# A change to a kernel

A Trainium2 kernel in raw Bass. Each change is traced through the code before it is run; then its result is given, and at the end why.

## The inputs

From the reference program:

~~~python
kernel_name = 'mk_gnn_resnorm_d4_gnn_r64_1907f9'
~~~

The reference program's inputs, by name, type and shape:

~~~text
x: float32 [100000, 128]
src: int32 [25000]
dst: int32 [25000]
edge_attr_128: float32 [25000, 128]
edge_weight: float32 [25000]
L0_gnn_W1: float32 [384, 128]
L0_gnn_b1: float32 [128]
L0_gnn_W2: float32 [128, 128]
L0_gnn_b2: float32 [128]
L0_gnn_U1: float32 [256, 128]
L0_gnn_ub1: float32 [128]
L0_gnn_U2: float32 [128, 128]
L0_gnn_ub2: float32 [128]
L0_gnn_ln_w: float32 [128]
L0_gnn_ln_b: float32 [128]
L1_gnn_W1_l: float32 [128, 128]
L1_gnn_b1: float32 [128]
L1_gnn_W1_r: float32 [128, 128]
L1_gnn_W2_l: float32 [128, 128]
L1_gnn_b2: float32 [128]
L1_gnn_W2_r: float32 [128, 128]
L2_gnn_W1: float32 [128, 128]
L2_gnn_b1: float32 [128]
L2_gnn_W2: float32 [128, 128]
L2_gnn_b2: float32 [128]
L3_gnn_kernel: float32 [128, 128]
L3_gnn_kernel1: float32 [128, 128]
L3_gnn_kernel2: float32 [128, 128]
L3_gnn_gamma: float32 [128]
L3_gnn_beta: float32 [128]
~~~

## The kernel

This version passes the check below. Parts that the changes do not touch are left out, as marked.

~~~python
from contextlib import ExitStack
import concourse.bass as bass
from concourse import mybir
ALU = mybir.AluOpType
ACT = mybir.ActivationFunctionType
AX = mybir.AxisListType
F32 = mybir.dt.float32
I32 = mybir.dt.int32
BF16 = mybir.dt.bfloat16
P = 128
D = 128
J = 4
# ... lines 13 to 20 left out
class Steps:
    def __init__(self, lanes, kind, names, unit=1):
        self.names, self.unit, self.lanes, self.kind = names, unit, lanes, kind
        self.base = [lane.reached[kind] for lane in lanes]
        self.sem = [lane.sems[kind] for lane in lanes]
    def done(self, name, i, b):
        n = len(self.names) * self.unit
        return self.sem[b], self.base[b] + (self.names.index(name) + 1) * self.unit + i * n
    def all(self, i, b):
        return self.done(self.names[-1], i, b)
    def close(self, b, iters):
        self.lanes[b].reached[self.kind] += iters * len(self.names) * self.unit
class Stream:
    def __init__(self, lanes, groups, chain, run, steps):
        self.slots, self.groups, self.chain, self.run, self.steps = len(lanes), groups, chain, run, steps
# ... lines 36 to 55 left out
        for back, s, b, step in table:
# ... lines 57 to 67 left out
def rows(t, j):
# ... lines 69 to 75 left out
def build(nc, x, src, dst, edge_attr, edge_weight, w, out):
    N = x.shape[0]
    E = src.shape[0]
    EG = -(-E // GR)
# ... lines 80 to 91 left out
    with ctx:
        k = K()
        def sb(name, shape, dt=F32):
            return ctx.enter_context(nc.sbuf_tensor(name, shape, dt))
        def sem(name):
            return ctx.enter_context(nc.semaphore(name))
# ... lines 98 to 123 left out
        lanes = [Lane(sem, n) for n in range(14)]
# ... lines 125 to 146 left out
        before = sb("before", [P, P])
        iota_bin = sb("iota_bin", [P, LO_CHUNKS])
        earlier = sb("earlier", [P, J, GR], BF16)
        eps = sb("eps", [P, 1])
# ... lines 151 to 174 left out
        with (
            nc.sbuf_tensor("fill", [1, 2 * P], I32) as fill,
            nc.sbuf_tensor("fill_weight", [1, P], F32) as fill_weight,
            nc.sbuf_tensor("nothing", [P, SLOTOF // P], I32) as nothing,
            nc.sbuf_tensor("bias_in", [3, 3, D], F32) as bias_in,
            nc.sbuf_tensor("bias_tmp", [3, 4, D], F32) as bias_tmp,
            nc.sbuf_tensor("bias_hi", [3, D], BF16) as bias_hi,
            nc.sbuf_tensor("centred", [P, D], F32) as centred,
            nc.sbuf_tensor("row_mean", [P, 1], F32) as row_mean,
            nc.Block() as block,
        ):
# ... lines 186 to 205 left out
            def _(dve):
# ... lines 207 to 221 left out
                for name in ("sage_b2", "gcn_b2"):
                    bias = bias_in[:, list(bias_rows).index(name), :]
# ... lines 224 to 242 left out
            def _(sp):
# ... lines 244 to 247 left out
                for j in range(J):
                    sp.dma_start(ln_w[:, j * D:(j + 1) * D], w["ln_w"].partition_broadcast(P)).then_inc(weights_in, 16)
                    sp.dma_start(ln_b[:, j * D:(j + 1) * D], w["ln_b"].partition_broadcast(P)).then_inc(weights_in, 16)
                for n, name in enumerate(bias_rows):
                    sp.dma_start(bias_in[:, n, :], w["rows"][name].partition_broadcast(3)).then_inc(weights_in, 16)
# ... lines 253 to 271 left out
        with ExitStack() as part:
            def tile(name, dt=F32, width=GR):
                return part.enter_context(nc.sbuf_tensor(name, [EG, width], dt))
# ... lines 275 to 286 left out
            sums = part.enter_context(nc.sbuf_tensor("sums", [1, EG], F32))
# ... lines 288 to 320 left out
            def _(act):
                act.wait_ge(sqrt_in, 1)
                nc.scalar.activation(tmp2[:], tmp[:], ACT.Sqrt).then_inc(act_line, 1)
            @block.vector
            def _(dve):
# ... lines 326 to 339 left out
                for n, (v, m, last) in enumerate(scans):
# ... lines 341 to 344 left out
                    if last:
                        link(dve, nc.vector.tensor_tensor_scan(sums[:], tail_rows[0:1, 1, :], tail_rows[0:1, 0, :], 0.0,
                                                               ALU.mult, ALU.add))
                        nc.vector.tensor_copy(carry[0:1, 1:EG], sums[0:1, 0:EG - 1]).then_inc(carry_row, 1)
                    else:
                        link(dve, nc.vector.tensor_tensor_scan(sums[0:1, ::-1], tail_rows[0:1, 1, ::-1],
                                                               tail_rows[0:1, 0, ::-1], 0.0, ALU.mult, ALU.add))
                        nc.vector.tensor_copy(carry[0:1, 0:EG - 1], sums[0:1, 1:EG]).then_inc(carry_row, 1)
# ... lines 353 to 384 left out
        def scatter(pool, target, idx, rows_in, j, s, limit=None):
# ... lines 386 to 388 left out
        def tiles(part, name, slots, *names, shape=(GR,), dt=F32):
            return [[part.enter_context(nc.sbuf_tensor(f"{name}_{n}{b}", [P, *shape], dt)) for b in range(slots)]
# ... lines 391 to 426 left out
        def norm_rows(target, source, moments, inv):
            for j in range(J):
                ins = nc.vector.tensor_scalar(rows(target, j), rows(source, j), moments[:, j, 0:1], inv[:, j:j + 1],
                                              ALU.subtract, ALU.mult)
            return ins
        def scale_rows(target, source, by):
            return nc.vector.tensor_tensor(target[:].rearrange("p (j f) -> p j f", j=J),
                                           source[:].rearrange("p (j f) -> p j f", j=J),
                                           by[:].unsqueeze(2).to_broadcast([P, J, D]), ALU.mult)
        def act_scale_rows(target, source, by):
            for j in range(J):
                ins = nc.scalar.activation(rows(target, j), rows(source, j), ACT.Copy, scale=by[:, j:j + 1])
            return ins
        def row_squares(squares, source, sums):
            for j in range(J):
                ins = nc.scalar.activation(rows(squares, j), rows(source, j), ACT.Square, accum_out=sums[:, j:j + 1])
# ... lines 443 to 450 stand in the diff
                def _(sp):
                    run_turns(sp, "sp", streams)
                    for s in streams:
                        for b in range(s.slots):
# ... lines 455 to 534 left out
            DV = Steps(lanes, "dve_done", [f"count{c}" for c in range(chunks)])
# ... lines 536 to 551 left out
        def bin_bases(n, chunks):
            with ExitStack() as part:
                sums = part.enter_context(nc.sbuf_tensor(f"bin_sums{n}", [P, chunks, EG], F32))
# ... lines 555 to 559 left out
                def _(dve):
# ... lines 561 to 569 left out
                    nc.vector.tensor_copy(totals[:], sums[:, :, EG - 1]).then_inc(totals_ready, 1)
# ... lines 571 to 579 left out
        def rank_stream(part, lanes, n, chunks, bank):
# ... lines 581 to 588 left out
            DV = Steps(lanes, "dve_done", [f"hot{c}" for c in range(chunks)] + [f"inner{j}" for j in range(J)] + ["rank"])
# ... lines 590 to 634 left out
            chain = [("sp", "load", 4)] + [("dve", f"hot{c}", 0.55) for c in range(chunks)]
# ... lines 636 to 639 left out
        def chain_stream(part, lanes, banks, dense):
            slots = len(lanes)
            name = "dense" if dense else "chain"
            xr, xT, hT, z, xb, x1, x2 = tiles(part, name, slots, "xr", "xT", "hT", "z", "xb", "x1", "x2")
            stats, = tiles(part, name, slots, "stats", shape=(J, 6))
            moments, = tiles(part, name, slots, "moments", shape=(J, 2))
            root, root4, sums, inv_sq, keep, keep_sq, var4 = tiles(part, name, slots, "root", "root4", "sums", "inv_sq", "keep",
                                                                   "keep_sq", "var4", shape=(J,))
            idx, = tiles(part, name, slots, "idx", shape=(J,), dt=I32)
            if dense:
                h1 = h2 = None
                squares = xT
            else:
                h1, h2, sq = tiles(part, name, slots, "h1", "h2", "sq")
                squares = sq
            x3 = z if not dense else x1
            to_table = [] if dense else ["h1_rows"]
# ... lines 657 to 669 stand in the diff
            LD = Steps(lanes, "loaded", ["x"], 16)
            ST = Steps(lanes, "stored", ["out"] if dense else ["x1", "h1", "x2", "h2", "x3"], 16)
            rows_in = LD if dense else GA
            def last_group(k, b):
                return dense and isinstance(k, int) and k * slots + b == DG - 1
# ... lines 675 to 705 left out
            def pool_part(pool, step, k, b):
                if step == "gather":
                    wait_alone(pool, *IX.all(k, b))
                    for j in range(J):
                        gather(pool, rows(xr[b], j), idx[b], x, j, GA.sem[b])
# ... lines 711 to 713 left out
                elif step == "ln0_w":
                    pool.wait_ge(*DV.done("ln0_norm", k, b))
                    nc.gpsimd.tensor_tensor(z[b][:], z[b][:], ln_w[:], ALU.mult).then_inc(PO.sem[b], 1)
                elif step == "ln0_x":
                    pool.wait_ge(*PO.done("ln0_w", k, b))
                    nc.gpsimd.tensor_tensor(z[b][:], z[b][:], xb[b][:], ALU.add).then_inc(PO.sem[b], 1)
            def pe_part(pe, step, k, b):
# ... lines 721 to 724 left out
                elif step == "upd_h":
                    pe.wait_ge(*AC.done("xT", k, b))
                    ins = features(bank, (W["upd_x"], xT[b]))
                elif step == "upd_o":
                    pe.wait_ge(*AC.done("upd_h", k, b))
                    ins = nodes(bank, "upd_b2", (W["upd_out"], hT[b]))
                elif step == "x1T":
                    pe.wait_ge(*DV.done("ln1_norm", k, b))
                    ins = to_cols(bank, x1[b])
                elif step == "sage_h":
                    pe.wait_ge(*AC.done("x1T", k, b))
                    ins = features(bank, (W["sage1_r"], xT[b]))
                elif step == "h1_rows":
                    pe.wait_ge(*AC.done("sage_h", k, b))
                    ins = to_rows(bank, hT[b])
                elif step == "sage_o":
                    pe.wait_ge(*AC.done("sage_h" if dense else "h1_rows", k, b))
                    ins = nodes(bank, "sage_b2", (W["sage2_r"], hT[b]))
                elif step == "x2T":
                    pe.wait_ge(*DV.done("ln2_norm", k, b))
                    ins = to_cols(bank, x2[b])
                elif step == "gcn_h":
                    pe.wait_ge(*AC.done("x2T", k, b))
                    ins = features(bank, (W["gcn1"], xT[b]))
                elif step == "h2_rows":
                    pe.wait_ge(*AC.done("gcn_h", k, b))
                    ins = to_rows(bank, hT[b])
                elif step == "gcn_o":
                    pe.wait_ge(*AC.done("gcn_h" if dense else "h2_rows", k, b))
                    ins = nodes(bank, "gcn_b2", (W["gcn2"], hT[b]))
                elif step == "sums":
                    pe.wait_ge(*DV.done("ln3_norm", k, b))
                    ins = feature_sums(bank, x3[b], keep[b], squares[b], keep_sq[b])
                ins.then_inc(PE.sem[b], 1)
            def act_part(act, step, k, b):
                bank = banks[b]
                if step in ("xT", "x1T", "x2T"):
                    act.wait_ge(*PE.done(step, k, b))
                    ins = nc.scalar.activation(xT[b][:], bank[:], ACT.Copy)
                elif step in ("upd_h", "sage_h", "gcn_h"):
                    act.wait_ge(*PE.done(step, k, b))
                    bias = colb[{"upd_h": "upd_b1", "sage_h": "sage_b1", "gcn_h": "gcn_b1"}[step]]
                    ins = nc.scalar.activation(hT[b][:], bank[:], ACT.Relu, bias=bias[:])
# ... lines 768 to 787 stand in the diff
                if step == "keep":
                    dve.wait_ge(*IX.all(k, b))
                    if last_group(k, b):
                        ins = nc.vector.tensor_scalar(keep[b][:], idx[b][:], 0.0, last_group_keep[:], ALU.is_lt, ALU.mult)
                    else:
                        ins = nc.vector.tensor_scalar(keep[b][:], idx[b][:], 0.0, None, ALU.is_lt)
                elif step in ("z0", "z2", "z3"):
                    made, residual = {"z0": ("upd_o", xr), "z2": ("sage_o", x1), "z3": ("gcn_o", x2)}[step]
                    dve.wait_ge(*PE.done(made, k, b))
                    ins = nc.vector.tensor_tensor(z[b][:], banks[b][:], residual[b][:], ALU.add)
                elif step in ("ln0_stats", "ln1_stats"):
                    dve.wait_ge(*(DV.done("z0", k, b) if step == "ln0_stats" else PO.done("ln0_x", k, b)))
                    ins = row_stats(stats[b], z[b])
# ... lines 801 to 825 stand in the diff
                    ins = nc.vector.tensor_tensor(bn_part[b][:], bn_part[b][:], banks[b][:, 0:2], ALU.add)
                ins.then_inc(DV.sem[b], 1)
            chain = [("sp", "load", 2.55)]
# ... lines 829 to 850 stand in the diff
                          (PE, AC, DV, PO, ST, IX, rows_in))
        def message_stream(part, lanes, banks):
            slots = len(lanes)
            sr, tr, er, sT, tT, eT, agg, xb, mask = tiles(part, "msg", slots, "sr", "tr", "er", "sT", "tT", "eT", "agg",
                                                          "xb", "mask")
            s_idx, t_idx = tiles(part, "msg", slots, "s_idx", "t_idx", shape=(J,), dt=I32)
            stats, = tiles(part, "msg", slots, "stats", shape=(J, 6))
            moments, = tiles(part, "msg", slots, "moments", shape=(J, 2))
# ... lines 859 to 867 stand in the diff
            GA = Steps(lanes, "gathered", [f"{n}{j}" for n in "st" for j in range(J)], 16)
            ST = Steps(lanes, "stored", ["x1"], 16)
            start_sums((agg,))
            def free(sp, k, b):
                wait_alone(sp, *ST.all(k, b))
            def sp_part(sp, step, k, b):
# ... lines 874 to 886 left out
                elif step == "store":
                    wait_alone(sp, *DV.done("ln1_norm", k, b))
                    sp.dma_start(dram_rows(table[X1], row), x1[b][:]).then_inc(ST.sem[b], 16)
            def pool_part(pool, step, k, b):
                if step == "gather":
                    wait_alone(pool, *IX.all(k, b))
                    for j in range(J):
                        gather(pool, rows(sr[b], j), s_idx[b], x, j, GA.sem[b])
                    for j in range(J):
                        gather(pool, rows(tr[b], j), t_idx[b], x, j, GA.sem[b])
# ... lines 897 to 899 left out
            def pe_part(pe, step, k, b):
# ... lines 901 to 904 left out
                elif step == "tT":
                    pe.wait_ge(*AC.done("sT", k, b))
                    ins = to_cols(bank, tr[b])
                elif step == "eT":
                    pe.wait_ge(*LD.all(k, b))
                    pe.wait_ge(*AC.done("tT", k, b))
                    ins = to_cols(bank, er[b])
                elif step == "msg_h":
                    pe.wait_ge(*AC.done("eT", k, b))
                    ins = features(bank, (W["msg_src"], sT[b]), (W["msg_dst"], tT[b]), (W["msg_edge"], eT[b]))
                elif step == "msg":
                    pe.wait_ge(*AC.done("msg_h", k, b))
                    ins = features(bank, (W["msg_out"], sT[b]))
                elif step == "upd_h":
                    pe.wait_ge(*DV.done("agg", k, b))
                    ins = features(bank, (W["upd_x"], tT[b]), (W["upd_agg"], agg[b]))
                elif step == "upd_o":
                    pe.wait_ge(*AC.done("upd_h", k, b))
# ... lines 923 to 931 stand in the diff
                    "sT": (sT, ACT.Copy, None), "tT": (tT, ACT.Copy, None), "eT": (eT, ACT.Copy, None),
                    "msg_h": (sT, ACT.Relu, "msg_b1"), "msg": (eT, ACT.Identity, "msg_b2"),
                    "upd_h": (sT, ACT.Relu, "upd_b1")}[step]
                more = {"bias": colb[bias][:]} if bias else {}
                nc.scalar.activation(target[b][:], banks[b][:], func, **more).then_inc(AC.sem[b], 1)
            def dve_part(dve, step, k, b):
                if step == "agg":
                    dve.wait_ge(*LD.all(k, b))
                    dve.wait_ge(*AC.done("msg", k, b))
                    carried(dve, DV, "agg", k, b, slots)
                    ins = nc.vector.tensor_tensor_scan(agg[b][:], mask[b][:], eT[b][:], agg[b - 1][:, GR - 1:GR],
                                                       ALU.mult, ALU.add)
                elif step == "z0":
                    dve.wait_ge(*PE.done("upd_o", k, b))
                    ins = nc.vector.tensor_tensor(z[b][:], banks[b][:], tr[b][:], ALU.add)
                elif step in ("ln0_stats", "ln1_stats"):
                    dve.wait_ge(*DV.done("z0" if step == "ln0_stats" else "ln0_x", k, b))
                    ins = row_stats(stats[b], z[b])
# ... lines 950 to 960 stand in the diff
                    ins = nc.vector.tensor_tensor(z[b][:], z[b][:], ln_w[:], ALU.mult)
                elif step == "ln0_x":
                    dve.wait_ge(*DV.done("ln0_w", k, b))
                    dve.wait_ge(*PO.done("xb", k, b))
                    ins = nc.vector.tensor_tensor(z[b][:], z[b][:], xb[b][:], ALU.add)
                ins.then_inc(DV.sem[b], 1)
            chain = [("sp", "load", 3), ("pool", "gather", 11), ("pool", "xb", .2), ("pe", "sT", .5), ("act", "sT", .7),
                     ("pe", "tT", .5), ("act", "tT", .7), ("pe", "eT", .5), ("act", "eT", .7), ("pe", "msg_h", 3),
# ... lines 969 to 977 stand in the diff
            slots = len(lanes)
            name = f"edge{stage}"
            gcn = stage >= 3
            hidden = stage in (1, 3)
            sr, tr, agg, v = tiles(part, name, slots, "sr", "tr", "agg", "v")
            tT = tiles(part, name, slots, "tT")[0] if stage != 3 else None
            yT, y = (sr, tr) if hidden else (None, v)
            mask, scale = tiles(part, name, slots, "mask", "scale")
            weight = tiles(part, name, slots, "weight")[0] if gcn else None
            res = tiles(part, name, slots, "res")[0] if not hidden else None
            dis_col, end_col, root, root4, sums, inv_sq, end_sq, var4 = tiles(
                part, name, slots, "dis_col", "end_col", "root", "root4", "sums", "inv_sq", "end_sq", "var4", shape=(J,))
            s_idx, o_idx = tiles(part, name, slots, "s_idx", "o_idx", shape=(J,), dt=I32)
            source = {1: X1, 2: H1, 3: X2S, 4: H2S}[stage]
# ... lines 992 to 1004 stand in the diff
            GA = Steps(lanes, "gathered", [f"s{j}" for j in range(J)], 16)
            ST = Steps(lanes, "stored", {1: ["h1"], 2: ["x2", "x2s"], 3: ["h2s"], 4: ["x3"]}[stage], 16)
            SC = Steps(lanes, "scattered", [f"out{j}" for j in range(J)], 16) if stage == 4 else None
            start_sums((agg,))
            def free(sp, k, b):
                wait_alone(sp, *ST.all(k, b))
                if stage == 4:
                    wait_alone(sp, *SC.all(k, b))
                    wait_alone(sp, *DV.all(k, b))
            def sp_part(sp, step, k, b):
# ... lines 1015 to 1017 left out
                if step == "load":
# ... lines 1019 to 1025 left out
                    sp.dma_start(scale[b][:], row_of_group(DIS if gcn else INV)).then_inc(LD.sem[b], 16)
# ... lines 1027 to 1036 left out
                elif step == "store":
                    if hidden:
                        wait_alone(sp, *AC.done("rows", k, b))
                        sp.dma_start(dram_rows(table[H1 if stage == 1 else H2S], row), y[b][:]).then_inc(ST.sem[b], 16)
                    elif stage == 2:
                        wait_alone(sp, *AC.done("by_dis", k, b))
                        sp.dma_start(dram_rows(x2_plain, row), y[b][:]).then_inc(ST.sem[b], 16)
                        sp.dma_start(dram_rows(table[X2S], row), sr[b][:]).then_inc(ST.sem[b], 16)
                    else:
                        wait_alone(sp, *DV.done("norm", k, b))
                        sp.dma_start(dram_rows(table[X3], row), y[b][:]).then_inc(ST.sem[b], 16)
            def pool_part(pool, step, k, b):
                if step == "gather":
                    wait_alone(pool, *IX.all(k, b))
                    for j in range(J):
                        gather(pool, rows(sr[b], j), s_idx[b], table[source], j, GA.sem[b])
                elif step == "scatter":
                    wait_alone(pool, *AC.done("out", k, b))
                    for j in range(J):
                        scatter(pool, out, o_idx[b], rows(sr[b], j), j, SC.sem[b], limit=N - 1)
            def pe_part(pe, step, k, b):
# ... lines 1058 to 1061 left out
                elif step == "tT":
                    pe.wait_ge(*LD.all(k, b))
                    pe.wait_ge(*DV.done("weighted" if gcn else "agg", k, b))
                    ins = to_cols(bank, tr[b])
                elif step in ("h", "o"):
                    pe.wait_ge(*DV.done("scaled" if gcn else "mean", k, b))
                    if not gcn:
                        pe.wait_ge(*AC.done("tT", k, b))
# ... lines 1070 to 1083 left out
                elif step == "sums":
                    pe.wait_ge(*DV.done("norm", k, b))
                    ins = feature_sums(bank, y[b], end_col[b], squares[b], end_sq[b])
                ins.then_inc(PE.sem[b], 1)
            def act_part(act, step, k, b):
                if step in ("tT", "h", "rows"):
                    act.wait_ge(*PE.done(step, k, b))
                    if step == "tT":
                        ins = nc.scalar.activation(tT[b][:], banks[b][:], ACT.Copy)
                    elif step == "h":
                        ins = nc.scalar.activation(yT[b][:], banks[b][:], ACT.Relu,
                                                   bias=colb["gcn_b1" if gcn else "sage_b1"][:])
                    else:
                        ins = nc.scalar.activation(y[b][:], banks[b][:], ACT.Copy)
# ... lines 1098 to 1114 stand in the diff
                if step == "weighted":
                    dve.wait_ge(*LD.all(k, b))
                    dve.wait_ge(*PE.done("sT", k, b))
                    ins = nc.vector.tensor_tensor(v[b][:], banks[b][:], weight[b][:], ALU.mult)
                elif step == "agg":
                    if gcn:
                        dve.wait_ge(*DV.done("weighted", k, b))
                    else:
                        dve.wait_ge(*LD.all(k, b))
                        dve.wait_ge(*PE.done("sT", k, b))
                    carried(dve, DV, "agg", k, b, slots)
                    ins = nc.vector.tensor_tensor_scan(agg[b][:], mask[b][:], (v[b] if gcn else banks[b])[:],
                                                       agg[b - 1][:, GR - 1:GR], ALU.mult, ALU.add)
                elif step == "self":
                    dve.wait_ge(*DV.done("agg", k, b))
                    dve.wait_ge(*PE.done("tT", k, b))
                    ins = nc.vector.tensor_tensor(v[b][:], banks[b][:], agg[b][:], ALU.add)
                elif step == "scaled":
                    dve.wait_ge(*DV.done("self", k, b))
                    ins = nc.vector.tensor_tensor(v[b][:], v[b][:], scale[b][:], ALU.mult)
                elif step == "mean":
                    dve.wait_ge(*DV.done("agg", k, b))
                    ins = nc.vector.tensor_tensor(v[b][:], agg[b][:], scale[b][:], ALU.mult)
                elif step == "h_scaled":
                    dve.wait_ge(*AC.done("h", k, b))
                    ins = nc.vector.tensor_tensor(yT[b][:], yT[b][:], scale[b][:], ALU.mult)
# ... lines 1141 to 1159 stand in the diff
                    ins = nc.vector.tensor_tensor(bn_part[b][:], bn_part[b][:], banks[b][:, 0:2], ALU.add)
                ins.then_inc(DV.sem[b], 1)
            chain = [("sp", "load", 3 if stage == 2 else 5), ("pool", "gather", 8), ("pe", "sT", .5)]
            chain += [("dve", "weighted", .9)] if gcn else []
            chain += [("dve", "agg", 1.5), ("pe", "tT", .5)]
            chain += [("dve", "self", .9), ("dve", "scaled", .8)] if gcn else [("act", "tT", .5), ("dve", "mean", .8)]
            if hidden:
                chain += [("pe", "h", 2), ("act", "h", .7)]
# ... lines 1168 to 1178 stand in the diff
                          (PE, AC, DV, LD, IX, GA, ST) + ((SC,) if SC else ()))
        def attention_stream(part, lanes, banks):
            slots = len(lanes)
            sr, dr, mask, xns, xnd, t1, t2, num, den = tiles(part, "att", slots, "sr", "dr", "mask", "xns", "xnd", "t1", "t2",
# ... lines 1183 to 1185 left out
            moments, = tiles(part, "att", slots, "moments", shape=(J, 2))
            root, inv_den = tiles(part, "att", slots, "root", "inv_den", shape=(J,))
            PE = Steps(lanes, "pe_done", ["sT", "k1", "sum1", "dT", "k2", "sum2", "den_rows", "map"])
            AC = Steps(lanes, "act_done", ["sT", "tanh1", "dT", "tanh2", "exp", "relu", "root"])
            DV = Steps(lanes, "dve_done", ["quad1", "quad2", "score", "leaky", "weighted", "num", "den", "inv_den", "z",
                                           "stats", "moments", "inv", "norm"])
# ... lines 1192 to 1205 left out
            def pool_part(pool, step, k, b):
                if step == "gather":
                    wait_alone(pool, *IX.all(k, b))
                    for t, idx in ((sr, s_idx), (dr, d_idx)):
                        for j in range(J):
                            gather(pool, rows(t[b], j), idx[b], table[X3], j, GA.sem[b])
                elif step == "scatter":
                    wait_alone(pool, *DV.done("norm", k, b))
                    for j in range(J):
                        scatter(pool, out, o_idx[b], rows(t2[b], j), j, SC.sem[b], limit=N - 1)
            def pe_part(pe, step, k, b):
# ... lines 1217 to 1220 left out
                elif step == "k1":
                    pe.wait_ge(*AC.done("sT", k, b))
# ... lines 1223 to 1244 left out
            def act_part(act, step, k, b):
                if step in ("sT", "dT"):
                    act.wait_ge(*PE.done(step, k, b))
                    ins = nc.scalar.activation((xns if step == "sT" else xnd)[b][:], banks[b][:], ACT.Identity,
                                               scale=bn_a[:], bias=bn_c[:])
# ... lines 1250 to 1259 left out
                elif step == "root":
                    act.wait_ge(*DV.done("moments", k, b))
                    ins = root_of(root[b], moments[b][:, :, 1])
                ins.then_inc(AC.sem[b], 1)
            def dve_part(dve, step, k, b):
# ... lines 1265 to 1280 left out
                elif step == "num":
                    dve.wait_ge(*LD.all(k, b))
                    dve.wait_ge(*DV.done("weighted", k, b))
# ... lines 1284 to 1302 left out
                elif step == "inv":
                    dve.wait_ge(*AC.done("root", k, b))
                    ins = nc.vector.reciprocal(root[b][:], root[b][:])
                elif step == "norm":
                    dve.wait_ge(*DV.done("inv", k, b))
                    ins = norm_rows(t2[b], dr[b], moments[b], root[b])
                ins.then_inc(DV.sem[b], 1)
            chain = [("sp", "load", 3), ("pool", "gather", 11), ("pe", "sT", .5), ("act", "sT", .7), ("pe", "k1", 1.2),
# ... lines 1311 to 1329 left out
        with ExitStack() as part:
            def tile(name, dt=F32, width=GR):
                return part.enter_context(nc.sbuf_tensor(name, [EG, width], dt))
# ... lines 1333 to 1383 left out
        with ExitStack() as part:
            def tile(name, dt=F32, width=GR):
                return part.enter_context(nc.sbuf_tensor(name, [EG, width], dt))
# ... lines 1387 to 1423 left out
        with ExitStack() as part:
            mean, square, var = (part.enter_context(nc.sbuf_tensor(n, [P, 1], F32)) for n in ("bn_mean", "bn_square", "bn_var"))
# ... lines 1426 to 1441 left out
            def _(act):
                act.wait_ge(var_ready, 1)
                nc.scalar.activation(var[:], var[:], ACT.Sqrt, bias=eps[:]).then_inc(root_ready, 1)
# ... lines 1445 to 1484 left out
~~~

## The check

Each version is built for the chip and then run in the instruction-level simulator with its race detector on. The run must end, and the outputs must be finite and agree with the reference within bounds. A version can fail by a data race, a semaphore race, a deadlock, NaN or inf, wrong values, a read of memory that it has not written, or a refusal by the build. The simulator fills memory that was never written with NaN and refuses most reads of bytes that still belong to an earlier tile.

## Change 1, to the kernel above

~~~diff
--- before.py
+++ after.py
@@ -443,8 +443,10 @@
             return ins
         def root_of(target, variance):
             return nc.scalar.activation(target[:], variance, ACT.Sqrt, bias=eps[:])
-        def root_of_sums(target, sums):
-            return nc.scalar.activation(target[:], sums[:], ACT.Sqrt, bias=eps[:], scale=1.0 / D)
+        def inv_root_of(target, variance):
+            return nc.scalar.activation(target[:], variance, ACT.Abs_reciprocal_sqrt, bias=eps[:])
+        def inv_root_of_sums(target, sums):
+            return nc.scalar.activation(target[:], sums[:], ACT.Abs_reciprocal_sqrt, bias=eps[:], scale=1.0 / D)
         def sweep(*streams):
             with nc.Block() as block:
                 @block.sync
@@ -657,13 +659,13 @@
             to_table2 = [] if dense else ["h2_rows"]
             PE = Steps(lanes, "pe_done", ["xT", "upd_h", "upd_o", "x1T", "sage_h"] + to_table + ["sage_o", "x2T", "gcn_h"]
                        + to_table2 + ["gcn_o"] + (["sums"] if dense else []))
-            AC = Steps(lanes, "act_done", ["xT", "upd_h", "ln0_root", "ln1_root", "x1T", "sage_h"] + to_table
-                       + ["ln2_squares", "ln2_root", "x2T", "gcn_h"] + to_table2 + ["ln3_squares", "ln3_root"]
-                       + (["ln4_root", "out"] if dense else []))
-            DV = Steps(lanes, "dve_done", (["keep"] if dense else []) + ["z0", "ln0_stats", "ln0_moments", "ln0_inv",
-                       "ln0_norm", "ln1_stats", "ln1_moments", "ln1_inv", "ln1_norm", "z2", "ln2_inv",
-                       "ln2_norm", "z3", "ln3_inv"] + (["inv_sq", "var4"] if dense else []) + ["ln3_norm"]
-                       + (["ln4_inv", "sums"] if dense else []))
+            AC = Steps(lanes, "act_done", ["xT", "upd_h", "ln0_inv", "ln1_inv", "x1T", "sage_h"] + to_table
+                       + ["ln2_squares", "ln2_inv", "x2T", "gcn_h"] + to_table2 + ["ln3_squares", "ln3_inv"]
+                       + (["ln4_inv", "out"] if dense else []))
+            DV = Steps(lanes, "dve_done", (["keep"] if dense else []) + ["z0", "ln0_stats", "ln0_moments",
+                       "ln0_norm", "ln1_stats", "ln1_moments", "ln1_norm", "z2",
+                       "ln2_norm", "z3"] + (["inv_sq", "var4"] if dense else []) + ["ln3_norm"]
+                       + (["sums"] if dense else []))
             PO = Steps(lanes, "pool_done", ["xb", "ln0_w", "ln0_x"])
             GA = Steps(lanes, "gathered", [f"x{j}" for j in range(J)], 16)
             IX = Steps(lanes, "listed", ["idx"], 16)
@@ -768,20 +770,20 @@
                 elif step in ("h1_rows", "h2_rows"):
                     act.wait_ge(*PE.done(step, k, b))
                     ins = nc.scalar.activation((h1 if step == "h1_rows" else h2)[b][:], bank[:], ACT.Copy)
-                elif step in ("ln0_root", "ln1_root"):
+                elif step in ("ln0_inv", "ln1_inv"):
                     act.wait_ge(*DV.done(step[:3] + "_moments", k, b))
-                    ins = root_of(root[b], moments[b][:, :, 1])
+                    ins = inv_root_of(root[b], moments[b][:, :, 1])
                 elif step in ("ln2_squares", "ln3_squares"):
                     act.wait_ge(*DV.done("z2" if step == "ln2_squares" else "z3", k, b))
                     ins = row_squares(squares[b], z[b], sums[b])
-                elif step in ("ln2_root", "ln3_root"):
+                elif step in ("ln2_inv", "ln3_inv"):
                     act.wait_ge(*AC.done(step[:3] + "_squares", k, b))
-                    ins = root_of_sums(root[b], sums[b])
-                elif step == "ln4_root":
+                    ins = inv_root_of_sums(root[b], sums[b])
+                elif step == "ln4_inv":
                     act.wait_ge(*DV.done("var4", k, b))
-                    ins = root_of_sums(root4[b], var4[b])
+                    ins = inv_root_of_sums(root4[b], var4[b])
                 elif step == "out":
-                    act.wait_ge(*DV.done("ln4_inv", k, b))
+                    act.wait_ge(*AC.done("ln4_inv", k, b))
                     ins = act_scale_rows(z[b], x3[b], root4[b])
                 ins.then_inc(AC.sem[b], 1)
             def dve_part(dve, step, k, b):
@@ -801,25 +803,21 @@
                 elif step in ("ln0_moments", "ln1_moments"):
                     wait_alone(dve, *DV.done(step[:3] + "_stats", k, b))
                     ins = row_moments(moments[b], stats[b])
-                elif step in ("ln0_inv", "ln1_inv", "ln2_inv", "ln3_inv", "ln4_inv"):
-                    dve.wait_ge(*AC.done(step[:3] + "_root", k, b))
-                    inv = (root4 if step == "ln4_inv" else root)[b]
-                    ins = nc.vector.reciprocal(inv[:], inv[:])
                 elif step in ("ln0_norm", "ln1_norm"):
-                    dve.wait_ge(*DV.done(step[:3] + "_inv", k, b))
+                    dve.wait_ge(*AC.done(step[:3] + "_inv", k, b))
                     ins = norm_rows((z if step == "ln0_norm" else x1)[b], z[b], moments[b], root[b])
                 elif step == "ln2_norm":
-                    dve.wait_ge(*DV.done("ln2_inv", k, b))
+                    dve.wait_ge(*AC.done("ln2_inv", k, b))
                     ins = scale_rows(x2[b], z[b], root[b])
                 elif step == "inv_sq":
-                    dve.wait_ge(*DV.done("ln3_inv", k, b))
+                    dve.wait_ge(*AC.done("ln3_inv", k, b))
                     ins = nc.vector.tensor_tensor(inv_sq[b][:], root[b][:], root[b][:], ALU.mult)
                 elif step == "var4":
                     dve.wait_ge(*DV.done("inv_sq", k, b))
                     nc.vector.tensor_tensor(keep_sq[b][:], inv_sq[b][:], keep[b][:], ALU.mult)
                     ins = nc.vector.tensor_tensor(var4[b][:], inv_sq[b][:], sums[b][:], ALU.mult)
                 elif step == "ln3_norm":
-                    dve.wait_ge(*DV.done("ln3_inv", k, b))
+                    dve.wait_ge(*AC.done("ln3_inv", k, b))
                     ins = scale_rows(x3[b], z[b], root[b])
                 elif step == "sums":
                     dve.wait_ge(*PE.done("sums", k, b))
@@ -829,22 +827,21 @@
             chain += [("dve", "keep", 0.1)] if dense else [("pool", "gather", 7)]
             chain += [("pool", "xb", 0.12), ("pe", "xT", 0.5), ("act", "xT", 0.5), ("pe", "upd_h", 1.2), ("act", "upd_h", 1.2),
                       ("pe", "upd_o", 1.47), ("dve", "z0", 0.85), ("dve", "ln0_stats", 0.65), ("dve", "ln0_moments", 0.7),
-                      ("act", "ln0_root", 0.5), ("dve", "ln0_inv", 0.21), ("dve", "ln0_norm", 1.72), ("pool", "ln0_w", 1.68),
-                      ("pool", "ln0_x", 2.02), ("dve", "ln1_stats", 1.3), ("dve", "ln1_moments", 0.9), ("act", "ln1_root", 0.35),
-                      ("dve", "ln1_inv", 0.3), ("dve", "ln1_norm", 1.22)]
+                      ("act", "ln0_inv", 0.6), ("dve", "ln0_norm", 1.72), ("pool", "ln0_w", 1.68),
+                      ("pool", "ln0_x", 2.02), ("dve", "ln1_stats", 1.3), ("dve", "ln1_moments", 0.9), ("act", "ln1_inv", 0.5),
+                      ("dve", "ln1_norm", 1.22)]
             chain += [] if dense else [("sp", "x1", 0)]
             chain += [("pe", "x1T", 0.9), ("act", "x1T", 0.9), ("pe", "sage_h", 1.2), ("act", "sage_h", 1.2)]
             chain += [] if dense else [("pe", "h1_rows", .5), ("act", "h1_rows", .7), ("sp", "h1", 0)]
-            chain += [("pe", "sage_o", 2.1), ("dve", "z2", 0.85), ("act", "ln2_squares", 2.7), ("act", "ln2_root", 0.4),
-                      ("dve", "ln2_inv", 0.42), ("dve", "ln2_norm", 0.34)]
+            chain += [("pe", "sage_o", 2.1), ("dve", "z2", 0.85), ("act", "ln2_squares", 2.7), ("act", "ln2_inv", 0.6),
+                      ("dve", "ln2_norm", 0.34)]
             chain += [] if dense else [("sp", "x2", 0)]
             chain += [("pe", "x2T", 0.5), ("act", "x2T", 0.5), ("pe", "gcn_h", 0.61), ("act", "gcn_h", 0.61)]
             chain += [] if dense else [("pe", "h2_rows", .5), ("act", "h2_rows", .7), ("sp", "h2", 0)]
-            chain += [("pe", "gcn_o", 2.1), ("dve", "z3", 1.68), ("act", "ln3_squares", 1.05), ("act", "ln3_root", 0.72),
-                      ("dve", "ln3_inv", 0.36)]
-            chain += [("dve", "inv_sq", 0.2), ("dve", "var4", 0.3), ("act", "ln4_root", 0.0)] if dense else []
+            chain += [("pe", "gcn_o", 2.1), ("dve", "z3", 1.68), ("act", "ln3_squares", 1.05), ("act", "ln3_inv", 0.85)]
+            chain += [("dve", "inv_sq", 0.2), ("dve", "var4", 0.3), ("act", "ln4_inv", 0.0)] if dense else []
             chain += [("dve", "ln3_norm", 1.44)]
-            chain += [("dve", "ln4_inv", 0.17), ("pe", "sums", 0.5), ("act", "out", 1.65), ("dve", "sums", 0.5), ("sp", "out", 1.65)]\
+            chain += [("pe", "sums", 0.5), ("act", "out", 1.65), ("dve", "sums", 0.5), ("sp", "out", 1.65)]\
                 if dense else [("sp", "x3", 3)]
             return Stream(lanes, DG if dense else EG, chain, {"sp": sp_part, "pool": pool_part, "pe": pe_part, "act": act_part,
                                              "dve": dve_part, "free": free},
@@ -859,9 +856,9 @@
             root, = tiles(part, "msg", slots, "root", shape=(J,))
             z, x1 = sr, er
             PE = Steps(lanes, "pe_done", ["sT", "tT", "eT", "msg_h", "msg", "upd_h", "upd_o"])
-            AC = Steps(lanes, "act_done", ["sT", "tT", "eT", "msg_h", "msg", "upd_h", "ln0_root", "ln1_root"])
-            DV = Steps(lanes, "dve_done", ["agg", "z0", "ln0_stats", "ln0_moments", "ln0_inv", "ln0_norm", "ln0_w", "ln0_x",
-                                           "ln1_stats", "ln1_moments", "ln1_inv", "ln1_norm"])
+            AC = Steps(lanes, "act_done", ["sT", "tT", "eT", "msg_h", "msg", "upd_h", "ln0_inv", "ln1_inv"])
+            DV = Steps(lanes, "dve_done", ["agg", "z0", "ln0_stats", "ln0_moments", "ln0_norm", "ln0_w", "ln0_x",
+                                           "ln1_stats", "ln1_moments", "ln1_norm"])
             PO = Steps(lanes, "pool_done", ["xb"])
             LD = Steps(lanes, "loaded", ["edge", "mask"], 16)
             IX = Steps(lanes, "listed", ["s", "t"], 16)
@@ -923,9 +920,9 @@
                     ins = nodes(bank, "upd_b2", (W["upd_out"], sT[b]))
                 ins.then_inc(PE.sem[b], 1)
             def act_part(act, step, k, b):
-                if step in ("ln0_root", "ln1_root"):
+                if step in ("ln0_inv", "ln1_inv"):
                     act.wait_ge(*DV.done(step[:3] + "_moments", k, b))
-                    root_of(root[b], moments[b][:, :, 1]).then_inc(AC.sem[b], 1)
+                    inv_root_of(root[b], moments[b][:, :, 1]).then_inc(AC.sem[b], 1)
                     return
                 act.wait_ge(*PE.done(step, k, b))
                 target, func, bias = {
@@ -950,11 +947,8 @@
                 elif step in ("ln0_moments", "ln1_moments"):
                     wait_alone(dve, *DV.done(step[:3] + "_stats", k, b))
                     ins = row_moments(moments[b], stats[b])
-                elif step in ("ln0_inv", "ln1_inv"):
-                    dve.wait_ge(*AC.done(step[:3] + "_root", k, b))
-                    ins = nc.vector.reciprocal(root[b][:], root[b][:])
                 elif step in ("ln0_norm", "ln1_norm"):
-                    dve.wait_ge(*DV.done(step[:3] + "_inv", k, b))
+                    dve.wait_ge(*AC.done(step[:3] + "_inv", k, b))
                     ins = norm_rows((z if step == "ln0_norm" else x1)[b], z[b], moments[b], root[b])
                 elif step == "ln0_w":
                     dve.wait_ge(*DV.done("ln0_norm", k, b))
@@ -969,9 +963,9 @@
                      ("act", "msg_h", .7), ("pe", "msg", 1.2), ("act", "msg", .7), ("dve", "agg", 1.6),
                      ("pe", "upd_h", 2), ("act", "upd_h", .7), ("pe", "upd_o", 1.5), ("dve", "z0", 1),
                      ("dve", "ln0_stats", 1), ("dve", "ln0_moments", .5),
-                     ("act", "ln0_root", .5), ("dve", "ln0_inv", .3), ("dve", "ln0_norm", .8), ("dve", "ln0_w", .8),
-                     ("dve", "ln0_x", .8), ("dve", "ln1_stats", 1), ("dve", "ln1_moments", .5), ("act", "ln1_root", .5),
-                     ("dve", "ln1_inv", .3), ("dve", "ln1_norm", .8), ("sp", "store", 3)]
+                     ("act", "ln0_inv", .5), ("dve", "ln0_norm", .8), ("dve", "ln0_w", .8),
+                     ("dve", "ln0_x", .8), ("dve", "ln1_stats", 1), ("dve", "ln1_moments", .5), ("act", "ln1_inv", .5),
+                     ("dve", "ln1_norm", .8), ("sp", "store", 3)]
             return Stream(lanes, EG, chain, {"sp": sp_part, "pool": pool_part, "pe": pe_part, "act": act_part,
                                              "dve": dve_part, "free": free}, (PE, AC, DV, PO, LD, IX, GA, ST))
         def edge_stream(part, lanes, banks, stage):
@@ -992,13 +986,13 @@
             z, squares = tr, tT
             PE = Steps(lanes, "pe_done", ["sT", "tT"] + {
                 1: ["h", "rows"], 2: ["o"], 3: ["h", "rows"], 4: ["o", "sums"]}[stage])
-            AC = Steps(lanes, "act_done", {1: ["tT", "h", "rows"], 2: ["tT", "squares", "root", "by_dis"], 3: ["h", "rows"],
-                                           4: ["squares", "root", "ln4_root", "out"]}[stage])
+            AC = Steps(lanes, "act_done", {1: ["tT", "h", "rows"], 2: ["tT", "squares", "inv", "by_dis"], 3: ["h", "rows"],
+                                           4: ["squares", "inv", "ln4_inv", "out"]}[stage])
             DV = Steps(lanes, "dve_done", {
                 1: ["agg", "mean"],
-                2: ["agg", "mean", "z", "inv", "norm"],
+                2: ["agg", "mean", "z", "norm"],
                 3: ["weighted", "agg", "self", "scaled", "h_scaled"],
-                4: ["weighted", "agg", "self", "scaled", "z", "inv", "inv_sq", "var4", "norm", "ln4_inv", "sums"]}[stage])
+                4: ["weighted", "agg", "self", "scaled", "z", "inv_sq", "var4", "norm", "sums"]}[stage])
             LD = Steps(lanes, "loaded", ["t", "mask", "scale"] + (["weight"] if gcn else []) + (["res"] if not hidden else [])
                        + {2: ["dis_col"], 4: ["end_col"]}.get(stage, []), 16)
             IX = Steps(lanes, "listed", ["s"] + (["o"] if stage == 4 else []), 16)
@@ -1098,17 +1092,17 @@
                 elif step == "squares":
                     act.wait_ge(*DV.done("z", k, b))
                     ins = row_squares(squares[b], z[b], sums[b])
-                elif step == "root":
+                elif step == "inv":
                     act.wait_ge(*AC.done("squares", k, b))
-                    ins = root_of_sums(root[b], sums[b])
+                    ins = inv_root_of_sums(root[b], sums[b])
                 elif step == "by_dis":
                     act.wait_ge(*DV.done("norm", k, b))
                     ins = act_scale_rows(sr[b], y[b], dis_col[b])
-                elif step == "ln4_root":
+                elif step == "ln4_inv":
                     act.wait_ge(*DV.done("var4", k, b))
-                    ins = root_of_sums(root4[b], var4[b])
+                    ins = inv_root_of_sums(root4[b], var4[b])
                 elif step == "out":
-                    act.wait_ge(*DV.done("ln4_inv", k, b))
+                    act.wait_ge(*AC.done("ln4_inv", k, b))
                     ins = act_scale_rows(sr[b], y[b], root4[b])
                 ins.then_inc(AC.sem[b], 1)
             def dve_part(dve, step, k, b):
@@ -1141,19 +1135,15 @@
                 elif step == "z":
                     dve.wait_ge(*PE.done("o", k, b))
                     ins = nc.vector.tensor_tensor(z[b][:], banks[b][:], res[b][:], ALU.add)
-                elif step in ("inv", "ln4_inv"):
-                    dve.wait_ge(*AC.done("root" if step == "inv" else "ln4_root", k, b))
-                    inv = (root if step == "inv" else root4)[b]
-                    ins = nc.vector.reciprocal(inv[:], inv[:])
                 elif step == "inv_sq":
-                    dve.wait_ge(*DV.done("inv", k, b))
+                    dve.wait_ge(*AC.done("inv", k, b))
                     ins = nc.vector.tensor_tensor(inv_sq[b][:], root[b][:], root[b][:], ALU.mult)
                 elif step == "var4":
                     dve.wait_ge(*DV.done("inv_sq", k, b))
                     nc.vector.tensor_tensor(end_sq[b][:], inv_sq[b][:], end_col[b][:], ALU.mult)
                     ins = nc.vector.tensor_tensor(var4[b][:], inv_sq[b][:], sums[b][:], ALU.mult)
                 elif step == "norm":
-                    dve.wait_ge(*DV.done("inv", k, b))
+                    dve.wait_ge(*AC.done("inv", k, b))
                     ins = scale_rows(y[b], z[b], root[b])
                 elif step == "sums":
                     dve.wait_ge(*PE.done("sums", k, b))
@@ -1168,11 +1158,11 @@
                 chain += [("dve", "h_scaled", .8)] if gcn else []
                 chain += [("pe", "rows", .5), ("act", "rows", .7), ("sp", "store", 3)]
             else:
-                chain += [("pe", "o", 2), ("dve", "z", 1), ("act", "squares", 1.3), ("act", "root", .4), ("dve", "inv", .3)]
+                chain += [("pe", "o", 2), ("dve", "z", 1), ("act", "squares", 1.3), ("act", "inv", .7)]
                 chain += [("dve", "inv_sq", .2), ("dve", "var4", .3)] if stage == 4 else []
                 chain += [("dve", "norm", .8)]
                 chain += [("act", "by_dis", 1), ("sp", "store", 3)] if stage == 2 else [
-                    ("sp", "store", 0), ("act", "ln4_root", .4), ("dve", "ln4_inv", .3), ("pe", "sums", .6), ("act", "out", 1),
+                    ("sp", "store", 0), ("act", "ln4_inv", .4), ("pe", "sums", .6), ("act", "out", 1),
                     ("dve", "sums", .2), ("pool", "scatter", 7)]
             return Stream(lanes, EG, chain, {"sp": sp_part, "pool": pool_part, "pe": pe_part, "act": act_part,
                                              "dve": dve_part, "free": free},
~~~

### Trace

1. The hunks, in order.
- Helpers: `root_of_sums` goes; `inv_root_of` and `inv_root_of_sums` arrive, ACT with `ACT.Abs_reciprocal_sqrt`. `root_of` stays.
- `chain_stream` name lists: each `_root` in AC becomes `_inv`, and every `_inv` leaves DV.
- `chain_stream` `act_part`: the new steps write `root`/`root4`; `out` now waits on AC "ln4_inv".
- `chain_stream` `dve_part`: the reciprocal branch goes; the norms and `inv_sq` wait on AC.
- `chain_stream` chain table: renamed and shortened.
- `message_stream`: the same in lists, `act_part`, `dve_part` and chain.
- `edge_stream`: the same in lists, `act_part` (`inv`, `ln4_inv`, `out`), `dve_part` and chain.
No tile, bank or shape changes.

2. Are the new activation's operands legal? `nc.scalar.activation(target[:], sums[:], ACT.Abs_reciprocal_sqrt, bias=eps[:], scale=1.0 / D)` has the same SBUF operands as the Sqrt it replaces: `[P, J]` in and out, `eps` `[P, 1]`, an immediate scale. The value is 1/sqrt(|sums/D + eps|), with a nonnegative argument. The Trainium skill's ScalarE page warns of `Rsqrt` and `Reciprocal`; it does not name this function, so acceptance by the builder cannot be settled from the print. It stays a small open risk.

3. Do the semaphore counts stay consistent? Dense AC: xT 1, upd_h 2, ln0_inv 3, ln1_inv 4, x1T 5, sage_h 6, ln2_squares 7, ln2_inv 8, x2T 9, gcn_h 10, ln3_squares 11, ln3_inv 12, ln4_inv 13, out 14. Dense DV: keep 1, z0 2, ln0_stats 3, ln0_moments 4, ln0_norm 5, ln1_stats 6, ln1_moments 7, ln1_norm 8, z2 9, ln2_norm 10, z3 11, inv_sq 12, var4 13, ln3_norm 14, sums 15. The chain table lists dve steps in that same order and act steps likewise. `done` computes from the list lengths, 14 and 15, so trip 1 begins at 14 and 15, and the last trip i at 14i and 15i. No printed line still names a removed step.

4. Do the ln0 to ln2 steps remain ordered? `ln0_norm` waits AC 3, raised by the writer of `root[b]`. `moments` comes from DVE step 4, which ACT step 3 awaited, so the AC wait carries it. Can `ln1_inv` overwrite `root[b]` while `ln0_norm` reads it? It waits DV 7, beyond 5. `ln2_inv` waits AC 7, whose squares step waited DV 9, beyond `ln1_norm` at 8. `ln3_inv` follows AC 11, which waited DV 11, beyond `ln2_norm` at 10. Each overwrite sits behind its last reader.

5. `inv_sq` waits AC 12 and reads `root[b]`. `var4` reads `sums[b]`, written at AC 11 and covered by 12. In the next trip, can DVE overwrite `var4[b]` before ACT has read it? That write needs AC 14 + 12 = 26, beyond 13. These hold.

6. `ln3_norm` waits AC 12 and runs `scale_rows(x3[b], z[b], root[b])`. In dense mode `x3 = z if not dense else x1`, so it writes `x1[b]` and reads `z[b]`. It raises DV to 14.

7. Now dense `out`: `act.wait_ge(*AC.done("ln4_inv", k, b))`, then `act_scale_rows(z[b], x3[b], root4[b])`. It reads `x1[b]`, written at DV 14, and writes `z[b]`, read by that same instruction. What orders it after DV 14? It waits AC 13. AC 13's step waits `DV.done("var4", k, b)`, which is DV 13. `var4` comes before `ln3_norm`, so the path stops one step short of the data.

8. The old code had DV positions inv_sq 16, var4 17, ln3_norm 18, ln4_inv 19. `out` waited 19, and that count on one lane's semaphore included 18. The removed reciprocal's wait therefore also carried the order on `x1[b]` and `z[b]`; the replacement carries only `root4[b]`.

9. Could something else close it? PE `sums` waits DV "ln3_norm", but `out` waits on no PE step. The chain table places `("dve", "ln3_norm", 1.44)` and `("pe", "sums", 0.5)` ahead of `("act", "out", 1.65)`, but those are places in a schedule on different engines. The Trainium skill's architecture overview says the engines run in parallel and synchronize only through semaphores. Another lane's ACT step falling between might wait on a later DVE instruction and order some trips by accident; `run_turns` is left out, so that cannot be counted.

10. First trip, k = 0, b = 0: DV reaches 13, ACT runs `ln4_inv`, AC becomes 13, and `out` becomes eligible. Meanwhile DVE issues four rows' worth of `ln3_norm`, a `[P, 4, 128]` multiply, 512 fp32 per partition. Both may run together. A middle trip i has the same gap: `out` needs AC 14i + 13, which needs DV 15i + 13, and the write is 15i + 14. In the last trip few or no other groups remain on the queues to supply an accidental wait.

11. Does `message_stream` hold? AC: ln0_inv 7, ln1_inv 8. DV: agg 1, z0 2, ln0_stats 3, ln0_moments 4, ln0_norm 5, ln0_w 6, ln0_x 7, ln1_stats 8, ln1_moments 9, ln1_norm 10. `ln1_inv` waits DV 9, past the reader at 5, and the store still waits `ln1_norm`. Nothing is lost there.

12. Edge stage 2: `by_dis` still waits `DV.done("norm", k, b)`, so its read of `y[b]` is covered; `norm` waits AC "inv". Stage 4: DV is weighted 1, agg 2, self 3, scaled 4, z 5, inv_sq 6, var4 7, norm 8, sums 9; AC is squares 1, inv 2, ln4_inv 3, out 4. `out` waits AC 3, which waits DV 7, yet reads `y[b]`, which is `v[b]`, written by `norm` at DV 8. This is the same gap again. The scatter then sends `sr[b]` after AC "out", so old `v` values could reach the output.

13. Weighing. The unordered pair of DVE `ln3_norm` and ACT `out` on `x1[b]` and `z[b]` is met first, with stage 4's `norm` and `out` on `v[b]` a second case. Wrong values could follow from stale reads, but the race detector should object at the access itself. A refusal of the new function is a lesser possibility. The forecast is a data race.

Verdict before the run: it fails with a data race (chance of passing: 5 in 100).

### Result

The version failed with a data race.

~~~text
RaceCondition: Single-core race (core 0)
READ(dense_x10) without proper synchronization with prior op WRITE(dense_x10) which is DVE instruction #8370, but this READ is only synchronized with DVE instructions through #8369.
Prior Instruction I-9861 : DVE TensorTensor wait:S[act_done0]>=446 out=[dt.float32@dense_x10_set:[[512, 128], [1, 512]]] in=[dt.float32@dense_z0_set:[[512, 128], [1, 512]], dt.float32@dense_root0_set:[[4, 128], [1, 4], [0, 128]]] op=AluOpType.mult  update:S[dve_done0]++1
Current Instruction I-8311 : ACT Activation wait:S[act_done0]>=447 out=[dt.float32@dense_z0_set:[[512, 128], [1, 128]]] in=[dt.float32@dense_x10_set:[[512, 128], [1, 128]], 0, dt.float32@dense_root40_set:[[4, 128], [1, 1]], 0] func=ActivationFunctionType.Copy 
~~~

## Trying a fix

Steps 7 and 12 found it. The message shows lane 0's `ln3_norm` (DVE #8370, waiting `act_done0` 446) unordered before `out` (447), which reaches only #8369. Both `out` steps keep the `ln4_inv` wait for `root4[b]` and need their DVE norm count too.

~~~diff
--- before.py
+++ after.py
@@ -785,4 +785,5 @@
                 elif step == "out":
                     act.wait_ge(*AC.done("ln4_inv", k, b))
+                    act.wait_ge(*DV.done("ln3_norm", k, b))
                     ins = act_scale_rows(z[b], x3[b], root4[b])
                 ins.then_inc(AC.sem[b], 1)
@@ -1104,4 +1105,5 @@
                 elif step == "out":
                     act.wait_ge(*AC.done("ln4_inv", k, b))
+                    act.wait_ge(*DV.done("norm", k, b))
                     ins = act_scale_rows(sr[b], y[b], root4[b])
                 ins.then_inc(AC.sem[b], 1)
~~~

The added counts, 14 in dense and 8 in stage 4, put each `out` behind the DVE write that it reads. No count changes. A cycle is unlikely: each norm needs only the earlier ACT `ln3_inv` or `inv`, and the chain places it ahead of `out`. The remaining risks are a later race in left-out lines and the accuracy of `Abs_reciprocal_sqrt`, which the race may have hidden. A pass is the likelier result. Chance of passing: 88 in 100.

The patched version passed the check.

The run confirms that both waits together pass the check; the patched version was not run on a chip. The dense wait removes the reported race. The stage 4 wait was not tested alone, so the run does not prove that it is needed. The patch cures the fault, keeps the move to ACT, and gives up an overlap of `out` with its norm that was never valid. No printed line shows another place to mend.

## Why change 1 failed

The Trainium skill's architecture overview gives the deciding rule: engines run in parallel and synchronize only through semaphores. Before the change, `DV.done("ln4_inv", k, b)` protected these lines, because a later count on DVE's semaphore also covered the norm before it. A wait on ACT's `ln4_inv` carries only the DVE counts that ACT had waited for by then, directly or through another engine; by the printed waits of one lane and trip the highest of these is `var4`, one step before the norm. A chip could therefore read stale rows, and in dense mode `out` could also overwrite `z[b]` while the norm still reads it.

The trace in hindsight. The forecast was right. Steps 7 and 8 decided it and hold: the first found where the wait's path ends, the second what had protected the read.

The result settles two doubts. Step 2's worry about the new function is closed as far as build and simulator go, since the failing version ran up to the race and the patched version passed with it. Step 9's possible accidental order through the left-out `run_turns` did not cover the reported trip. The message does not tell which trip that was, because the streams that set the lane's base count are in left-out lines. Step 12's stage 4 gap is not in the message. The patched version adds a wait there too, but no run tested that gap alone.

To carry over. When a step moves to another engine and a consumer's wait follows it, list every buffer the consumer touches and check that its waits together still reach the last writer of each, and the last readers of each that it overwrites, because a later count on the old semaphore may have covered more than the step it names.
